# A change to a kernel

A Trainium2 kernel in Tile. Each change is traced through the code before it is run; then its result is given, and at the end why.

## The inputs

The reference program's inputs, by name, type and shape:

~~~text
x: float32 [4, 256, 128]
ctx_1024: float32 [4, 512, 128]
mask_BxS2_bk0: bool [4, 512]
mask_BxS2_bf1: bool [4, 512]
mask_1x1xSxS2_if1: int32 [1, 1, 256, 512]
L0_attn_W_qkv: float32 [128, 384]
L0_attn_b_qkv: float32 [384]
L0_attn_W_proj: float32 [128, 128]
L0_attn_b_proj: float32 [128]
L0_xattn_q_w: float32 [128, 128]
L0_xattn_q_b: float32 [128]
L0_xattn_kv_w: float32 [128, 256]
L0_xattn_kv_b: float32 [256]
L0_xattn_proj_w: float32 [128, 128]
L0_xattn_proj_b: float32 [128]
L0_ffn_gate_w: float32 [128, 32]
L0_ffn_shared_gate_w: float32 [128, 256]
L0_ffn_shared_up_w: float32 [128, 256]
L0_ffn_shared_down_w: float32 [256, 128]
L0_ffn_routed_gate_w: float32 [32, 128, 256]
L0_ffn_routed_up_w: float32 [32, 128, 256]
L0_ffn_routed_down_w: float32 [32, 256, 128]
L1_attn_Wqkv: float32 [384, 128]
L1_attn_Wout: float32 [128, 128]
L1_xattn_Wq: float32 [128, 128]
L1_xattn_bq: float32 [128]
L1_xattn_Wk: float32 [128, 128]
L1_xattn_bk: float32 [128]
L1_xattn_Wv: float32 [128, 128]
L1_xattn_bv: float32 [128]
L1_xattn_Wo: float32 [128, 128]
L1_xattn_bo: float32 [128]
L1_ffn_gate_w: float32 [8, 128]
L1_ffn_w1: float32 [8, 512, 128]
L1_ffn_w2: float32 [8, 128, 512]
L1_ffn_w3: float32 [8, 512, 128]
L2_attn_Wq: float32 [128, 128]
L2_attn_bq: float32 [128]
L2_attn_Wk: float32 [128, 128]
L2_attn_bk: float32 [128]
L2_attn_Wv: float32 [128, 128]
L2_attn_bv: float32 [128]
L2_attn_Wo: float32 [128, 128]
L2_attn_bo: float32 [128]
L2_xattn_gm: float32 [128]
L2_xattn_bm: float32 [128]
L2_xattn_gl: float32 [128]
L2_xattn_bl: float32 [128]
L2_xattn_Wq: float32 [128, 1024]
L2_xattn_Wk: float32 [128, 1024]
L2_xattn_Wv: float32 [128, 1024]
L2_xattn_Wo: float32 [1024, 128]
L2_ffn_gate_w: float32 [8, 128]
L2_ffn_w1: float32 [8, 128, 512]
L2_ffn_b1: float32 [8, 512]
L2_ffn_w2: float32 [8, 512, 128]
L2_ffn_b2: float32 [8, 128]
L3_attn_mask: bool [1, 1, 256, 256]
L3_attn_Wq_down: float32 [32, 128]
L3_attn_Wkv_down: float32 [32, 128]
L3_attn_Wq_up: float32 [128, 32]
L3_attn_Wk_up: float32 [128, 32]
L3_attn_Wv_up: float32 [128, 32]
L3_attn_Wout: float32 [128, 128]
L3_xattn_Wq: float32 [128, 128]
L3_xattn_bq: float32 [128]
L3_xattn_Wk: float32 [128, 128]
L3_xattn_bk: float32 [128]
L3_xattn_Wv: float32 [128, 128]
L3_xattn_bv: float32 [128]
L3_xattn_Wo: float32 [128, 128]
L3_xattn_bo: float32 [128]
L3_ffn_w1: float32 [512, 128]
L3_ffn_w2: float32 [128, 512]
~~~

## The kernel

This version passes the check below. Parts that the changes do not touch are left out, as marked.

~~~python
from contextlib import ExitStack, contextmanager
import numpy as np
import concourse.bass as bass
import concourse.tile as tile
from concourse import mybir
from concourse._compat import with_exitstack
F32 = mybir.dt.float32
BF16 = mybir.dt.bfloat16
U8 = mybir.dt.uint8
I32 = mybir.dt.int32
U32 = mybir.dt.uint32
AF = mybir.ActivationFunctionType
ALU = mybir.AluOpType
AX = mybir.AxisListType
PSUM = bass.MemoryType.PSUM
P = 128
B, S, D, H = 4, 256, 128, 16
NT = B * S // P
SK = 512
NKT = SK // P
HD = 8
SCALE8 = HD ** -0.5
# ... lines 23 to 29 stand in the diff
    p[..., :HD] = w.reshape(w.shape[0], 4, 4, HD)
    return p.reshape(w.shape[0], 512)
def _pad_bias(b):
    p = np.zeros((4, 4, 32), b.dtype)
    p[..., :HD] = b.reshape(4, 4, HD)
    return np.ascontiguousarray(p.reshape(4, P).T)
def _col(b):
    return b[:, None]
def _chunks(w):
    n = w.shape[0] // P
    return w.reshape(n, P, -1).transpose(1, 0, 2).reshape(P, -1)
def _cat(*parts):
    return np.ascontiguousarray(np.concatenate(parts, axis=1))
def _words(m):
    return np.ascontiguousarray(m).view(np.int32)
def _constants():
# ... lines 46 to 57 left out
    after = p[:, None] < p[None, :]
    upto = np.concatenate([after[:, :32], p[:, None] <= p[None, :32]], 1)
    parts = (ident, tril, m72, m4, iota, trig, gm, gs, p[:, None], after, upto)
    return _cat(*[a.astype(np.float32) for a in parts])
# ... lines 62 to 65 left out
def _layout(i):
# ... lines 67 to 69 left out
    a["ctx"] = f["ctx_1024"].reshape(B * SK, D)
    m = f["mask_BxS2_bk0"]
    a["mbk0"] = _words(m.reshape(1, B * SK))
    a["mbk0T"] = _words(m.reshape(B, NKT, P).transpose(2, 0, 1).reshape(P, B * NKT))
    m = f["mask_BxS2_bf1"]
    a["mbf1"] = _words(m.reshape(1, B * SK))
    a["mbf1T"] = _words(m.reshape(B, NKT, P).transpose(2, 0, 1).reshape(P, B * NKT))
    a["mif1"] = f["mask_1x1xSxS2_if1"].reshape(S, SK)
# ... lines 78 to 111 left out
    a["w3f"] = _cat(f["L3_ffn_w1"].T, _chunks(f["L3_ffn_w2"].T))
    a["rows"] = np.concatenate([
# ... lines 114 to 138 left out
def decoder(ctx: ExitStack, tc: tile.TileContext, dr, out):
    nc = tc.nc
    V, A, G, T = nc.vector, nc.scalar, nc.gpsimd, nc.tensor
    const = ctx.enter_context(tc.tile_pool(name="const", bufs=1))
    small = ctx.enter_context(tc.tile_pool(name="small", bufs=4))
# ... lines 144 to 146 left out
    psum = [None]
    def ps(tag):
        cols = 1024 if tag == "sc" else 512
        return psum[0].tile([P, cols], F32, tag=tag, name=tag, bufs=BANKS.get(tag, 2))
    @contextmanager
    def psum_pool(name):
        with tc.tile_pool(name=name, bufs=2, space=PSUM) as psum[0]:
            yield
    def load(name, dtype=F32, shape=None, src=None, pool=None, on=None):
        src = dr[name] if src is None else src
        shape = list(src.shape) if shape is None else shape
# ... lines 158 to 169 left out
    rows = load("rows", shape=[P, 12 * P], src=dr["rows"].to_broadcast([P, 12 * P]))
    cn = const.tile([P, B * NKT, D], F32, tag="cn", name="cn")
    nc.sync.dma_start(cn, dr["ctx"].rearrange("(t p) d -> p t d", p=P))
# ... lines 173 to 176 left out
    def row(n, m=1):
        return rows[:, n * P : (n + m) * P]
# ... lines 179 to 185 left out
    after = const.tile([P, P], BF16, tag="after", name="after")
# ... lines 187 to 192 left out
    G.memset(upto[:, P:], 10.0)
    V.tensor_copy(upto[:, :P], cst[:, _C_TRIL:_C_M72])
    onesb = const.tile([P, P], BF16, tag="onesb", name="onesb")
    G.memset(onesb, 1.0)
    iotab = const.tile([P, P], BF16, tag="iotab", name="iotab")
    V.tensor_copy(iotab, iota)
    V.tensor_copy(after, cst[:, _C_AFTER:_C_UPTO])
    V.tensor_copy(upto_bf, cst[:32, _C_UPTO:_C_END])
    slots = const.tile([32, 8], F32, tag="slots", name="slots")
    V.tensor_scalar(slots, iota[:32, :8], float(P), None, ALU.mult)
    halves = const.tile([P, 2], F32, tag="halves", name="halves")
    G.memset(halves, -0.5)
# ... lines 205 to 211 left out
    def normalise(srcs, dsts, on=None):
        n = len(srcs)
        mv = small.tile([P, 2, 2], F32, tag="mv", name="mv")
        for i, s in enumerate(srcs):
            st = small.tile([P, 6], F32, tag="st", name="st")
            V.bn_stats(st, s)
            V.bn_aggr(mv[:, i, :], st)
        ve = small.tile([P, 2], F32, tag="ve", name="ve")
        G.tensor_scalar(ve[:, :n], mv[:, :n, 1], EPS, None, ALU.add)
        rs = small.tile([P, 2], F32, tag="rs", name="rs")
        G.tensor_tensor(rs[:, :n], ve[:, :n], halves[:, :n], ALU.pow)
        for i, (s, d) in enumerate(zip(srcs, dsts)):
            (on or V).tensor_scalar(
                d, s, mv[:, i, 0:1], rs[:, i : i + 1], ALU.subtract, ALU.mult
            )
    def transposed(srcs, dst, move=evacuate, tag="pt"):
        for c in range(0, len(srcs), 4):
            some = srcs[c : c + 4]
            tp = ps(tag)
            for i, s in enumerate(some):
                T.transpose(tp[:, i * P : (i + 1) * P], s, ident)
            move(dst[:, c * P : (c + len(some)) * P], tp[:, : len(some) * P])
    def normalised_T(b, pool, dst=None, keep=None, tag="pt", on=None):
        if dst is None:
            dst = pool.tile([P, S], F32, tag="xnT", name="xnT", bufs=3)
        xn = []
        for i in range(2):
            n = keep[2 * b + i] if keep else pool.tile([P, D], F32, tag="xn", name="xn", bufs=4)
            xn.append(n)
        normalise([x[2 * b], x[2 * b + 1]], xn, on)
        transposed(xn, dst, tag=tag)
        return dst
    cT = const.tile([P, B * SK], F32, tag="cT", name="cT")
    def padded_queries(pool, ps_, bias, scale):
        qT = pool.tile([P, 4, S], F32, tag="qT", name="qT")
        pv = ps_.rearrange("p (g s) -> p g s", g=4)
        for g in range(4):
            V.tensor_scalar(qT[:, g, :], pv[:, g, :], bias[:, g : g + 1], scale, ALU.add, ALU.mult)
        return qT
    def project(w, rhs, n=4):
        acc = ps("sc")
        for g in range(n):
            T.matmul(
                acc[:, g * S : (g + 1) * S], lhsT=w[:, g * P : (g + 1) * P], rhs=rhs,
# ... lines 256 to 263 stand in the diff
        oT = pool.tile([P, P], F32, tag="oT", name="oT")
        transposed([o], oT)
        y = ps("ms")
        T.matmul(y[:, :P], lhsT=oT, rhs=wo, start=True, stop=True)
        V.tensor_tensor(x[t], x[t], y[:, :P], ALU.add)
    def divided(pool, po, n, d):
        pv = po[:, : n * (d + 1)].rearrange("p (h e) -> p h e", h=n)
        rd = small.tile([P, H], F32, tag="rd", name="rd")
        V.reciprocal(rd[:, :n], pv[:, :, d])
        o = pool.tile([P, n * d], F32, tag="o", name="o")
        V.tensor_tensor(
            o.rearrange("p (h d) -> p h d", h=n), pv[:, :, :d],
            rd[:, :n].unsqueeze(2).to_broadcast([P, n, d]), ALU.mult,
        )
        return o
    def probs_T(pool, p, n):
        blocks = []
        for c in range(0, n, 4):
            m = min(4, n - c)
            tp = ps("pt")
            for i in range(m):
                T.transpose(tp[:, i * P : (i + 1) * P], p[:, (c + i) * P : (c + i + 1) * P], ident)
            sb = pool.tile([P, 512], F32, tag="pT", name="pT", bufs=4)
            evacuate(sb[:, : m * P], tp[:, : m * P])
            blocks += [sb[:, i * P : (i + 1) * P] for i in range(m)]
        return blocks
    def add_bias(t, n):
        G.tensor_tensor(x[t], x[t], row(n), ALU.add)
    def attn_pool(st, name):
        return st.enter_context(tc.tile_pool(name=name, bufs=2))
    def key_mask(pool, name, keep):
        rows_ = pool.tile([P, B * SK // 4], I32, tag="mrow", name="mrow", bufs=1)
        nc.sync.dma_start(rows_, dr[name].to_broadcast([P, B * SK // 4]))
        cols = pool.tile([P, B * NKT // 4], I32, tag="mcol", name="mcol", bufs=1)
        nc.sync.dma_start(cols, dr[name + "T"])
        out = []
        for t, dtype in ((rows_, BF16), (cols, F32)):
            t = t.bitcast(U8)
            m = pool.tile(list(t.shape), dtype, tag=f"n{t.shape[1]}", name=f"n{t.shape[1]}", bufs=1)
            if keep:
                V.tensor_scalar(m, t, 0.0, NEG, ALU.is_equal, ALU.mult)
            else:
                V.tensor_scalar(m, t, NEG, None, ALU.mult)
            out.append(m)
        return out
    def spread(fns, start, end):
        n = len(fns)
        return [(start + (end - start) * (i + 0.5) / n, f) for i, f in enumerate(fns)]
    def call(f, *args):
        return lambda *more: f(*args, *more)
    class Unit:
        def __init__(u, b, nk, weights, prelude, context, q_bias=None, k_bias=None, v_bias=None,
                     rows_mask=None, row_mask=None, cols_mask=None, key_bias=None, clip=False):
            u.b, u.nk, u.weights, u.prelude, u.context = b, nk, weights, prelude, context
# ... lines 318 to 324 stand in the diff
            t = pool.tile([P, n_keys // P, H, 32], F32, tag=f"v{i}", name=f"v{i}", bufs=1)
            V.memset(t, 0.0)
            V.memset(t[:, :, :, HD : HD + 1], 1.0)
            vbuf.append(t)
            t = pool.tile([P, 2, 4, 32], BF16, tag=f"mp{i}", name=f"mp{i}", bufs=1)
            V.memset(t, 0.0)
            mbuf.append(t)
# ... lines 332 to 338 stand in the diff
            else:
                A.activation(q, acc, AF.Identity, bias=u.q_bias, scale=SCALE8)
            u.qm = pool.tile([P, 4, S], F32, tag="qm", name="qm", bufs=3)
# ... lines 342 to 348 stand in the diff
            else:
# ... lines 350 to 356 stand in the diff
                    start=True, stop=True,
                )
            src = vp[:, : u.nk].rearrange("p (t h d) -> p t h d", t=u.nkt, h=H)
            dst = u.v[:, : u.nkt, :, :HD]
            if u.v_bias is None:
                V.tensor_copy(dst, src)
            else:
                bias = u.v_bias.rearrange("p (h d) -> p h d", h=H)
# ... lines 365 to 370 stand in the diff
                sc = ps("s1").rearrange("p (h k) -> p h k", h=per)
                def mask(j=j, sc=sc):
                    T.matmul(
                        sc[:, 0, :], lhsT=onesb[32 * j : 32 * j + 1, :],
                        rhs=u.row_mask[32 * j : 32 * j + 1, :], start=True, stop=False,
                    )
                def score(i, r=r, sc=sc):
                    T.matmul(
                        sc[:, i, :], lhsT=u.qm[r, g + i, qt * P : (qt + 1) * P], rhs=u.kc[r, :],
                        start=u.row_mask is None, stop=True,
                    )
                def read(j=j, sc=sc):
                    if u.rows_mask is None:
                        V.tensor_reduce(u.mx[:, qt, j, g : g + per], sc, AX.X, ALU.max)
                        return
                    for i in range(per):
                        junk = pool.tile([P, SK], BF16, tag="junk", name="junk")
                        V.tensor_tensor_reduce(
                            junk[:, : u.nk], sc[:, i, :], u.rows_mask(qt), 1.0, -3e38, ALU.add,
                            ALU.max, accum_out=u.mx[:, qt, j, g + i : g + i + 1],
                        )
                steps = [call(score, i) for i in range(per)]
                if u.row_mask is not None:
                    steps = [mask] + steps
                head.append(steps[0])
                tail += steps[1:]
                reads.append(read)
            return [], head, tail, reads
        def parts(u):
            mp = mbuf[u.n % 2]
            V.tensor_copy(mp[:, :, :, 0:4], u.mx)
            r1 = small.tile([P, 2, 4, 4], F32, tag="r1", name="r1")
# ... lines 403 to 409 stand in the diff
                )
            u.mT = pool.tile([P, S], BF16, tag="mT", name="mT")
            evacuate(u.mT, tp[:, :S])
        def columns_of(u, gp, kt, half):
            first = kt * P if u.clip else 0
            masks, heads, reads = [], [[], [], []], []
            for j, r in row_tiles(half):
                sc = ps("s1").rearrange("p (g q) -> p g q", g=2)[:, :, first:]
# ... lines 418 to 422 left out
                def less(i, j=j, sc=sc):
                    r = slice(32 * j, 32 * j + 12)
                    T.matmul(
                        sc[:, i, :], lhsT=selg[r, gp + i, :], rhs=u.mT[r, :],
                        start=u.cols_mask is None and i == 0, stop=False,
                    )
                def score(r=r, sc=sc):
                    T.matmul(
                        sc, lhsT=u.kc[r, kt * P : (kt + 1) * P], rhs=u.qm[r, gp : gp + 2, first:],
                        start=u.clip, stop=True,
                    )
                def read(j=j, sc=sc):
                    p = u.pr[gp, kt, j] = pool.tile([P, 2, S], F32, tag="pr", name="pr", bufs=12)
                    dst = p[:, :, first:]
                    if u.clip:
                        cl = pool.tile([P, 2, S], F32, tag="cl", name="cl", bufs=4)[:, :, first:]
                        V.scalar_tensor_tensor(
                            cl, sc, -10.0,
                            upto[:, : S - first].unsqueeze(1).to_broadcast([P, 2, S - first]),
# ... lines 442 to 444 left out
                    elif u.key_bias is None:
# ... lines 446 to 448 left out
                if u.cols_mask is not None:
                    masks.append(mask)
                if not u.clip:
                    heads[0].append(call(less, 0))
                    heads[1].append(call(less, 1))
                heads[2].append(score)
                reads.append(read)
            return masks, heads[0] + heads[1] + heads[2], [], reads
        def weighted(u, gp, kt, i):
            if kt + i == 0:
                u.po[gp] = ps("o1").rearrange("p (g q) -> p g q", g=2)
            first = kt * P if u.clip else 0
            for j in range(4):
                T.matmul(
                    u.po[gp][32 * j : 32 * j + 32, i, first:], lhsT=u.v[:, kt, 4 * j + gp + i, :],
                    rhs=u.pr[gp, kt, j][:, i, first:], start=kt + i == 0, stop=kt + i == u.nkt,
                )
            if kt + i == u.nkt:
                u.os = pool.tile([P, 2, S], F32, tag="os", name="os")
                A.copy(u.os, u.po[gp])
# ... lines 469 to 475 stand in the diff
                    T.transpose(tp[:, n * P : (n + 1) * P], u.os[:, i, qt * P : (qt + 1) * P], ident)
            tv = tp.rearrange("p (t g j d) -> p t g j d", t=2, g=2, j=4)
            rd = small.tile([P, 2, 2, 4], F32, tag="rd4", name="rd4")
            V.reciprocal(rd, tv[:, :, :, :, HD])
            for qt in range(2):
                V.tensor_tensor(
                    u.on[:, qt, :, gp : gp + 2, :].rearrange("p j g d -> p g j d"),
                    tv[:, qt, :, :, :HD],
                    rd[:, qt].unsqueeze(3).to_broadcast([P, 2, 4, HD]), ALU.mult,
                )
# ... lines 486 to 495 stand in the diff
                    rhs=u.weights[3], start=True, stop=True,
                )
            V.tensor_tensor(
                xs[:, 2 * u.b : 2 * u.b + 2, :], xs[:, 2 * u.b : 2 * u.b + 2, :],
                y[:, :S].rearrange("p (t d) -> p t d", t=2), ALU.add,
            )
        def prelude(u):
            return [call(f, u) for f in u.prelude] + [call(queries, u), call(keys, u)]
# ... lines 504 to 510 stand in the diff
        def beat(*steps):
            made = [f(half) for f, half in steps]
            for k in range(3):
                for m in made:
                    for f in m[k]:
                        f()
# ... lines 517 to 549 stand in the diff
                gp, kt = 2 * (i // u.nkt), i % u.nkt
                at = (i + 1) / len(columns) + 1.01 * step
                late += [(at, call(weighted, u, gp, kt, 0)), (at + step, call(weighted, u, gp, kt, 1))]
                if kt == u.nkt - 1:
                    late += [(at + 2 * step, call(divided_by_sums, u, gp))]
            at = late[-1][0]
            late += [(at + step, call(transposed_result, u)), (at + 2 * step, call(added, u))]
            return spread(out, 0.0, 1.0), late, step
        def run(items):
            for _, f in sorted(items, key=lambda i: i[0]):
# ... lines 560 to 573 stand in the diff
            own, late, step = back(n)
            run(own + front(n) + carried + [i for i in late if i[0] < 1.0])
            following = 1.0
            if n + 1 < len(units):
                following = units[n].nkt / units[n + 1].nkt
            carried = [((at - 1.0) * following, f) for at, f in late if at >= 1.0]
        run(carried)
    def scaled(pool, bias):
        t = pool.tile([P, 1], F32, tag="qb", name="qb", bufs=2)
        V.tensor_scalar(t, bias, SCALE8, None, ALU.mult)
        return t
    def self_units(pool, w, biased, clip, first_row):
# ... lines 586 to 592 stand in the diff
        return [
            Unit(
                b, S, [w[:, i * P : (i + 1) * P] for i in range(4)], [source],
                lambda u, i: u.source[:, i * P : (i + 1) * P], clip=clip,
                **dict(q_bias=q_bias, k_bias=w[:, 513:514], v_bias=row(first_row)) if biased else {},
            )
            for b in range(B)
        ]
# ... lines 601 to 607 stand in the diff
            u.key_source = cT[:, u.b * SK : (u.b + 1) * SK]
            context(u.b)
        return [
            Unit(
                b, SK, [w[:, i * P : (i + 1) * P] for i in range(4)], [source, key_source],
                lambda u, i: u.key_source[:, i * P : (i + 1) * P],
                q_bias=q_bias, k_bias=w[:, 513:514], v_bias=row(first_row),
                **{k: m(b) for k, m in masks.items()},
            )
            for b in range(B)
        ]
    def low_rank_units(pool, w, **masks):
# ... lines 620 to 627 stand in the diff
            u.source, u.key_source = u.latent[0:32, :], u.latent[32:64, :]
        weights = [up[0:32, 0:128], up[32:64, 0:128], up[32:64, 128:256], w[:, 64:192]]
        return [
            Unit(
                b, S, weights, [source], lambda u, i: u.latent[32:64, i * P : (i + 1) * P], **masks
            )
            for b in range(B)
        ]
    def all_normalised_T(pool, keep=None, tag="pt"):
        xnT = pool.tile([P, NT * P], F32, tag="xnT", name="xnT", bufs=1)
        for b in range(B):
            normalised_T(b, pool, dst=xnT[:, b * S : (b + 1) * S], keep=keep, tag=tag)
        return xnT
    def logits_of(pool, xnT, w, n, tag="ms"):
        lp = ps(tag)
        for t in range(NT):
            T.matmul(
                lp[:, t * n : (t + 1) * n], lhsT=xnT[:, t * P : (t + 1) * P], rhs=w,
# ... lines 646 to 648 left out
        A.copy(lg, lp[:, : NT * n].rearrange("p (t e) -> p t e", t=NT))
        return lg
    def top(pool, lg, k):
        mx = pool.tile([P, NT, 8], F32, tag="mx", name="mx", bufs=1)
        ix = pool.tile([P, NT, 8], U32, tag="ix", name="ix", bufs=1)
        n = lg.shape[2]
        for t in range(NT):
            V.max(mx[:, t, :], lg[:, t, :])
            V.max_index(ix[:, t, :], mx[:, t, :], lg[:, t, :])
# ... lines 658 to 660 left out
        for i in range(k):
# ... lines 662 to 666 left out
            hot.append(oh)
        return mx, hot
    def blocks_of(pool, hots, size, widths):
        n_e = hots[0].shape[2]
        n = len(hots) * NT
        hb = pool.tile([P, n, n_e], BF16, tag="hb", name="hb", bufs=1)
        for i, h in enumerate(hots):
            V.tensor_copy(hb[:, i * NT : (i + 1) * NT, :], h)
        sums = small.tile([P, 32], F32, tag="hsum", name="hsum")[:, :n_e]
        V.tensor_reduce(sums, hb.rearrange("p t e -> p e t"), AX.X, ALU.add)
        sumsb = small.tile([P, 32], BF16, tag="hsumb", name="hsumb")[:, :n_e]
        V.tensor_copy(sumsb, sums)
        count = ps("t")[:n_e, :1]
        T.matmul(count, lhsT=sumsb, rhs=onesb[:, :1], start=True, stop=True)
        rank = ps("g")[:, : n * n_e]
        T.matmul(rank, lhsT=after, rhs=hb.rearrange("p t e -> p (t e)"), start=True, stop=False)
# ... lines 683 to 688 left out
        cs = small.tile([32, 1], F32, tag="cs", name="cs")[:n_e]
        V.tensor_copy(cs, count)
        nb = small.tile([32, 8], F32, tag="nb", name="nb")[:n_e]
        V.tensor_scalar(nb, slots[:n_e], cs, None, ALU.is_lt)
        V.tensor_reduce(cs, nb, AX.X, ALU.add)
        nbb = small.tile([32, P], BF16, tag="nbb", name="nbb")[:n_e]
        V.tensor_scalar(nbb, onesb[:n_e], cs, None, ALU.mult)
        cum = ps("t")[:, :64]
        T.matmul(cum, lhsT=nbb, rhs=upto_bf[:n_e], start=True, stop=True)
        base = small.tile([P, 32], F32, tag="base", name="base")[:, :n_e]
        V.tensor_scalar(base, cum[:, :n_e], float(P), None, ALU.mult)
        to = pool.tile([P, n, n_e], F32, tag="to", name="to", bufs=1)
        V.tensor_tensor(
            to, rank.rearrange("p (t e) -> p t e", t=n),
            base.unsqueeze(1).to_broadcast([P, n, n_e]), ALU.add,
        )
        V.tensor_tensor(to, to, hb, ALU.mult)
        slot = small.tile([P, 16], F32, tag="slot", name="slot")[:, :n]
        V.tensor_reduce(slot, to, AX.X, ALU.add)
        index = small.tile([P, 16], I32, tag="index", name="index", bufs=1)[:, :n]
        V.tensor_copy(index, slot)
        split = small.tile([P, 2, 16], I32, tag="split", name="split")[:, :, :n]
# ... lines 711 to 756 left out
    def mixture(pool, n_e, hots, weights, rows_, wh, wd, activate, biases=None):
# ... lines 758 to 765 left out
        groups = [range(b, min(b + 4, size)) for b in range(0, size, 4)]
# ... lines 767 to 779 left out
        def rows_T(b):
            tp = ps("t")[:, :P]
# ... lines 782 to 799 left out
        def turned(b):
            tp = ps("t")
# ... lines 802 to 862 left out
        unsettled.extend(call(settle, b) for b in range(B))
# ... lines 864 to 876 left out
    def ffn0(wh):
        with ExitStack() as st:
# ... lines 879 to 881 left out
            xnT = all_normalised_T(pool, keep=[xn[:, t, :] for t in range(NT)], tag="t")
# ... lines 883 to 916 left out
    def ffn1(wh, wd):
        with ExitStack() as st:
            pool = expert_pools(st, "ffn1")
            xn = pool.tile([P, NT, D], F32, tag="xna", name="xna", bufs=1)
            xnT = all_normalised_T(pool, keep=[xn[:, t, :] for t in range(NT)], tag="t")
            mx, hots = top(pool, logits_of(pool, xnT, gates[:, 32:40], 8, tag="t"), 2)
# ... lines 923 to 934 left out
    def ffn2():
        with ExitStack() as st:
# ... lines 937 to 949 left out
            xnT = all_normalised_T(pool, keep=[xn[:, t, :] for t in range(NT)], tag="t")
# ... lines 951 to 954 left out
            pr = pool.tile([P, NT, 8], F32, tag="pr", name="pr", bufs=1)
# ... lines 956 to 960 left out
            mx, hots = top(pool, pr, 2)
# ... lines 962 to 975 left out
    def strided_attention():
        w = w1x
        nj = SK // 16
        with ExitStack() as st:
# ... lines 980 to 983 left out
            kp = ps("ms")
# ... lines 985 to 999 left out
            vp = ps("ms")
# ... lines 1001 to 1023 left out
            for b in range(B):
                xnT = normalised_T(b, pool)
                qT = padded_queries(pool, project(w[:, 0:512], xnT), w[:, 1280:1284], SCALE8)
                for qt in range(2):
# ... lines 1028 to 1044 left out
                    po = ps("ms")
# ... lines 1046 to 1051 left out
    def linear_attention():
        w = w2a
        with ExitStack() as st:
            pool = attn_pool(st, "l2a")
            aT = pool.tile([P, S, B], F32, tag="aT", name="aT", bufs=1)
            for b in range(B):
                settle()
                xnT = normalised_T(b, pool)
                feats, vals = [], []
                for i in range(2):
                    pp = ps("ms")
                    T.matmul(
                        pp[:, :384], lhsT=xnT[:, i * P : (i + 1) * P], rhs=w[:, 0:384],
# ... lines 1065 to 1067 left out
                    V.tensor_tensor(
                        qk.rearrange("p h d -> p (h d)"), pp[:, :256], row(6, 2), ALU.add
                    )
                    v = pool.tile([P, H, HD + 1], F32, tag="v", name="v", bufs=4)
                    G.memset(v[:, :, HD : HD + 1], 1.0)
                    V.tensor_tensor(
                        v[:, :, :HD], pp[:, 256:384].rearrange("p (h d) -> p h d", h=H),
                        row(8).rearrange("p (h d) -> p h d", h=H), ALU.add,
                    )
                    m = small.tile([P, 32], F32, tag="m32", name="m32")
                    V.tensor_reduce(m, qk, AX.X, ALU.max)
                    V.tensor_tensor(
                        qk, qk, m.unsqueeze(2).to_broadcast([P, 32, HD]), ALU.subtract
                    )
                    A.activation(qk, qk, AF.Exp)
                    r = small.tile([P, 32], F32, tag="r32", name="r32")
                    V.tensor_reduce(r, qk, AX.X, ALU.add)
                    V.reciprocal(r, r)
                    V.tensor_tensor(qk, qk, r.unsqueeze(2).to_broadcast([P, 32, HD]), ALU.mult)
                    cq = pool.tile([P, 32, HD], F32, tag="cq", name="cq")
                    V.tensor_scalar(cq, qk, -1.0, 1.0, ALU.mult, ALU.add)
                    f = pool.tile([P, 2, 2, H, 2, HD], F32, tag="f", name="f", bufs=4)
                    for br, src in enumerate((qk, cq)):
                        for s in range(2):
                            for z in range(2):
# ... lines 1093 to 1095 left out
                                if z == 0:
                                    G.tensor_scalar(dst, part, c, None, ALU.mult)
                                else:
                                    V.tensor_scalar(dst, part, c, None, ALU.mult)
                    feats.append(f.rearrange("p z b h s d -> p z b (h s d)"))
                    vals.append(v)
                kvp = ps("ms")
# ... lines 1103 to 1113 left out
                V.tensor_tensor(
                    kv, kvp[:, :288].rearrange("p (n c) -> p n c", n=4),
                    m72.unsqueeze(1).to_broadcast([P, 4, 72]), ALU.mult,
                )
                for i in range(2):
# ... lines 1119 to 1121 left out
                    po = ps("ms")
                    for n in range(4):
                        T.matmul(
                            po[:, n * 72 : (n + 1) * 72], lhsT=fT[:, n * P : (n + 1) * P],
                            rhs=kv[:, n, :], start=True, stop=True,
                        )
                    pv = po[:, :288].rearrange("p (h e) -> p h e", h=32)
                    z = small.tile([P, 32], F32, tag="z32", name="z32")
                    V.tensor_scalar(z, pv[:, :, HD], 1e-6, None, ALU.max)
                    V.reciprocal(z, z)
                    o2 = pool.tile([P, 2, P], F32, tag="o2", name="o2")
                    V.tensor_tensor(
                        o2.rearrange("p b (h d) -> p (b h) d", h=H), pv[:, :, :HD],
                        z.unsqueeze(2).to_broadcast([P, 32, HD]), ALU.mult,
                    )
                    o = pool.tile([P, P], F32, tag="o", name="o")
                    V.tensor_tensor(o, o2[:, 0, :], o2[:, 1, :], ALU.add)
# ... lines 1139 to 1144 stand in the diff
                y = ps("ms")
                T.matmul(
                    y[:, :P], lhsT=flat[:, t * P : (t + 1) * P], rhs=w[:, 384:512],
                    start=True, stop=True,
                )
                V.tensor_tensor(x[t], x[t], y[:, :P], ALU.add)
    def latent_attention():
        w = w2x
        hd = 64
        nk = SK + S
        nkt = nk // P
        gm, bm, gl, bl = (w[:, 4096 + i : 4097 + i] for i in range(4))
        units = [(b, f) for b in range(B) for f in range(2)]
        hrow = [slice(0, hd), slice(hd, P)]
        with ExitStack() as st:
# ... lines 1160 to 1163 left out
            G.memset(nought, 0.0)
            lbuf = []
            for i in range(2):
                t = pool.tile([P, 2, 2, hd], BF16, tag=f"lp{i}", name=f"lp{i}", bufs=1)
                G.memset(t, 0.0)
                lbuf.append(t)
            kvT, kT, qT, v, lT, oT = {}, {}, {}, {}, {}, {}
            def gained(gain, bias):
                return lambda d, s: V.tensor_scalar(d, s, gain, bias, ALU.mult, ALU.add)
            def norms(b):
                kvT[b] = pool.tile([P, nk], F32, tag="kvT", name="kvT")
                cl = [pool.tile([P, D], F32, tag="xn", name="xn", bufs=6) for _ in range(4)]
                for i in range(0, 4, 2):
                    normalise([cn[:, 4 * b + i, :], cn[:, 4 * b + i + 1, :]], cl[i : i + 2])
                transposed(cl, kvT[b][:, :SK], gained(gm, bm), tag="f")
# ... lines 1179 to 1181 left out
                transposed(xl, kvT[b][:, SK:], gained(gl, bl), tag="f")
            def keys_and_queries(u, c):
                b, f = units[u]
                wc = slice((4 * f + c) * P, (4 * f + c + 1) * P)
                wq, wk = w[:, 0:1024][:, wc], w[:, 1024:2048][:, wc]
# ... lines 1187 to 1189 left out
                T.matmul(kp, lhsT=wk, rhs=kvT[b][:, :SK], start=True, stop=True)
                evacuate(k[:, :SK], kp)
                kp = ps("f")
                T.matmul(kp[:, :S], lhsT=wk, rhs=kvT[b][:, SK:], start=True, stop=True)
                T.matmul(kp[:, S:], lhsT=wq, rhs=kvT[b][:, SK:], start=True, stop=True)
                evacuate(k[:, SK:], kp[:, :S])
                A.activation(q, kp[:, S:], AF.Copy, scale=SCALE64)
            def values_of(u, kt):
# ... lines 1198 to 1200 left out
                vp = ps("f")
                T.matmul(
                    vp, lhsT=kvT[b][:, kt * P : (kt + 1) * P],
                    rhs=w[:, 2048 + 512 * f : 2048 + 512 * (f + 1)], start=True, stop=True,
                )
                evacuate(v[u][:, kt, :], vp)
            tops = {}
            def rows_of(u, c, step):
                b, f = units[u]
                if c == 0 and step == 0:
# ... lines 1211 to 1213 left out
                if step == 0:
                    tops["mx"] = small.tile([P, 2, 2, 2], F32, tag="mxl", name="mxl")
# ... lines 1216 to 1219 left out
                mx, ss = tops["mx"], tops["sc"]
                ntop, total = tops[u]
                sc = [ps("f") for _ in range(2)]
                if step == 0:
# ... lines 1224 to 1254 left out
            def parts(u):
                ntop, total = tops[u]
                ls = small.tile([P, 2, 2, 4], F32, tag="mx", name="mx")
                A.activation(ls, total, AF.Ln)
                V.tensor_tensor(ls, ls, ntop, ALU.subtract)
                mp = lbuf[u % 2]
# ... lines 1261 to 1265 left out
                tp = psum[0].tile([P, 1024], BF16, tag="f", name="f", bufs=3)
# ... lines 1267 to 1272 left out
            pr, po = {}, {}
            def probabilities(u, g, kt):
# ... lines 1275 to 1289 left out
                for h in range(2):
                    p = pr[u, g, kt, h] = pool.tile([P, 2, S], F32, tag="pr", name="pr", bufs=6)
                    if kt < NKT:
                        A.activation(
                            p, sc[h], AF.Exp, bias=neg1T[:, NKT * b + kt : NKT * b + kt + 1]
# ... lines 1295 to 1297 left out
            def weighted(u, g, kt):
                b, f = units[u]
                if kt == 0:
                    po[u, g] = ps("o").rearrange("p (c q) -> p c q", c=2)
                for i in range(2):
                    for h in range(2):
                        n = 2 * (2 * g + i) + h
                        T.matmul(
                            po[u, g][hrow[h], i, :], lhsT=v[u][:, kt, n * hd : (n + 1) * hd],
                            rhs=pr[u, g, kt, h][:, i, :], start=kt + i == 0, stop=kt + i == nkt,
                        )
                if kt == nkt - 1:
                    if g == 0:
                        oT[u] = pool.tile([P, 4, S], F32, tag="oT", name="oT", bufs=3)
                    V.tensor_copy(oT[u][:, 2 * g : 2 * g + 2, :], po[u, g])
            def project_out(u, qt):
                b, _ = units[u]
                y = ps("f")
                for c in range(8):
                    T.matmul(
                        y[:, :P], lhsT=oT[u - 1 + c // 4][:, c % 4, qt * P : (qt + 1) * P],
                        rhs=w[:, 3072 + c * P : 3072 + (c + 1) * P], start=c == 0, stop=c == 7,
                    )
                V.tensor_tensor(x[2 * b + qt], x[2 * b + qt], y[:, :P], ALU.add)
# ... lines 1322 to 1326 left out
            def front(u):
                out = []
                if u + 1 < len(units):
                    out += spread(all_of(rows_of, u + 1, range(4), range(3)), 0.0, 0.75)
                    out += [(0.76, lambda: parts(u + 1))]
                    out += spread(all_of(values_of, u + 1, range(nkt)), 0.1, 0.95)
                if u + 2 < len(units):
                    if u % 2 == 0:
                        out += [(0.05, lambda: norms(units[u + 2][0]))]
                    out += spread(all_of(keys_and_queries, u + 2, range(4)), 0.2, 1.0)
                return out
            def back(u):
                turns = [(g, kt) for g in range(2) for kt in range(nkt)]
                fns = []
                for i, (g, kt) in enumerate(turns):
                    fns.append(lambda g=g, kt=kt: probabilities(u, g, kt))
                    late = (u, *turns[i - 1]) if i else (u - 1, 1, nkt - 1)
                    if late[0] >= 0:
                        fns.append(lambda a=late: weighted(*a))
                    if i in (1, 2) and u and units[u - 1][1] == 1:
                        fns.append(lambda qt=i - 1: project_out(u - 1, qt))
                return spread(fns, 0.0, 1.0)
            def run(items):
                for _, f in sorted(items, key=lambda i: i[0]):
# ... lines 1351 to 1353 left out
                keys_and_queries(0, c)
            first = spread(all_of(rows_of, 0, range(4), range(3)), 0.0, 0.9)
            first += spread(all_of(values_of, 0, range(nkt)), 0.0, 1.0)
            first += spread(all_of(keys_and_queries, 1, range(4)), 0.0, 1.0)
            run(first + [(0.9, lambda: parts(0))])
            for u in range(len(units)):
                run(back(u) + front(u))
            u = len(units) - 1
# ... lines 1362 to 1394 stand in the diff
                V.tensor_scalar(am, am, EPS, None, ALU.max)
                sc = small.tile([P, 1], F32, tag="qs", name="qs")
                V.reciprocal(sc, am)
                V.tensor_scalar(sc, sc, 127.0, None, ALU.mult)
                un = small.tile([P, 1], F32, tag="un", name="un")
                V.reciprocal(un, sc)
                V.tensor_tensor(un, un, ws[:, m : m + 1], ALU.mult)
                q = pool.tile([P, n * P], F32, tag=f"q{n}", name=f"q{n}")
                V.tensor_scalar(q, src, sc, MAGIC, ALU.mult, ALU.add)
                V.tensor_scalar(q, q, MAGIC + 127.0, MAGIC - 128.0, ALU.min, ALU.max)
                qT = pool.tile([P, n * P], BF16, tag=f"qT{n}", name=f"qT{n}")
                transposed(
                    [q[:, i * P : (i + 1) * P] for i in range(n)], qT,
                    lambda d, s: V.tensor_scalar(d, s, MAGIC, None, ALU.subtract),
                )
                return qT, un
            for t in range(NT):
# ... lines 1412 to 1415 left out
                T.matmul(hp, lhsT=qT, rhs=wq[0], start=True, stop=True)
                h = pool.tile([P, 512], F32, tag="h", name="h")
                A.activation(h, hp, AF.Gelu, scale=un)
                qT, un = quantise(h, 4, 1)
                y = ps("ms")
                for ic in range(4):
                    T.matmul(
                        y[:, :P], lhsT=qT[:, ic * P : (ic + 1) * P],
                        rhs=wq[1][:, ic * P : (ic + 1) * P], start=ic == 0, stop=ic == 3,
                    )
# ... lines 1426 to 1432 stand in the diff
        mi = pool.tile([P, n, k], I32, tag="mi", name="mi", bufs=1)
        nc.sync.dma_start(mi, dr[name].rearrange("(t p) k -> p t k", p=P))
        src = mi.bitcast(U8) if words else mi
        m = pool.tile(list(src.shape), BF16, tag=f"n{name}", name=f"n{name}", bufs=1)
        V.tensor_scalar(m, src, 0.0, NEG, ALU.is_equal, ALU.mult)
        return m
    def layer_0(wh):
        with ExitStack() as st:
# ... lines 1441 to 1447 left out
            units += cross_units(
                pool, w0x, 2, context_T,
                row_mask=lambda b: neg0[:, b * SK : (b + 1) * SK],
                key_bias=lambda b: lambda kt: neg0T[:, NKT * b + kt : NKT * b + kt + 1],
            )
            woven(pool, units, SK)
    def layer_1(loads):
        with ExitStack() as st:
# ... lines 1456 to 1458 left out
            units[2].prelude.append(loads)
            woven(pool, units, S)
    def layer_3():
        with ExitStack() as st:
# ... lines 1463 to 1465 left out
            mf, mfT = added_mask(pool, "mif1", 2, False), added_mask(pool, "mif1T", NKT, False)
# ... lines 1467 to 1473 left out
            woven(pool, units, SK)
# ... lines 1475 to 1482 left out
    late = ctx.enter_context(tc.tile_pool(name="late", bufs=1))
    w = {}
    with tc.tile_pool(name="e1", bufs=1) as experts:
        def loads(u):
            for k in ("w1x", "e1h", "e1d", "w2a", "w2x", "w3a", "w3x", "w3f"):
                w[k] = load(k, pool=experts if k[0] == "e" else late, on=A)
        layer_1(loads)
        w1x, w2a, w2x, w3a, w3x, w3f = (w[k] for k in ("w1x", "w2a", "w2x", "w3a", "w3x", "w3f"))
# ... lines 1491 to 1499 left out
def kernel(**inputs):
# ... lines 1501 to 1504 left out
    dr = {
        k: nc.dram_tensor(f"in_{k}", a.shape, mybir.dt.from_np(a.dtype), kind="ExternalInput").ap()
# ... lines 1507 to 1513 left out
~~~

## The check

Each version is built for the chip and then run in the instruction-level simulator with its race detector on. The run must end, and the outputs must be finite and agree with the reference within bounds. A version can fail by a data race, a semaphore race, a deadlock, NaN or inf, wrong values, a read of memory that it has not written, or a refusal by the build. The simulator fills memory that was never written with NaN and refuses most reads of bytes that still belong to an earlier tile. Tile gives a tile its slot at its first write; tiles of one tag take their slots in the order in which the code first writes them, while other ready work may be reordered; a deadlock over slots is found when the kernel is built.

## Change 1, to the kernel above

~~~diff
--- before.py
+++ after.py
@@ -23,7 +23,7 @@
 SCALE64 = 64 ** -0.5
 EPS = 1e-5
 NEG = -1e30
-BANKS = {"s1": 5, "o1": 1, "f": 3, "s": 4, "o": 1, "g": 4}
+BANKS = {"s1": 7, "o1": 1, "f": 3, "s": 4, "o": 1, "g": 4}
 MAGIC = 12582912.0
 def _pad_heads(w):
     p = np.zeros((w.shape[0], 4, 4, 32), w.dtype)
@@ -256,8 +256,8 @@
                 start=True, stop=True,
             )
         return acc
-    def product(lhsT, rhs):
-        acc = ps("ms")[:, : rhs.shape[1]]
+    def product(lhsT, rhs, tag):
+        acc = ps(tag)[:, : rhs.shape[1]]
         T.matmul(acc, lhsT=lhsT, rhs=rhs, start=True, stop=True)
         return acc
     def finish(pool, t, o, wo):
@@ -318,7 +318,7 @@
             u.q_bias, u.k_bias, u.v_bias = q_bias, k_bias, v_bias
             u.rows_mask, u.row_mask, u.cols_mask = rows_mask, row_mask, cols_mask
             u.key_bias, u.clip, u.nkt = key_bias, clip, nk // P
-            u.pr, u.po = {}, {}
+            u.mx, u.pr, u.po = None, {}, {}
     def woven(pool, units, n_keys):
         vbuf, mbuf = [], []
         for i in range(2):
@@ -332,7 +332,7 @@
         def row_tiles(half):
             return [(j, slice(32 * j, 32 * j + 32)) for j in (2 * half, 2 * half + 1)]
         def queries(u):
-            acc = product(u.weights[0], u.source)
+            acc = product(u.weights[0], u.source, "s1")
             q = pool.tile([P, S], F32, tag="q", name="q")
             if u.q_bias is None:
                 A.activation(q, acc, AF.Copy, scale=SCALE8)
@@ -342,7 +342,7 @@
             for g in range(4):
                 G.tensor_scalar(u.qm[:, g, :], q, gmask[:, g : g + 1], None, ALU.mult)
         def keys(u):
-            acc = product(u.weights[1], u.key_source)
+            acc = product(u.weights[1], u.key_source, "s1")
             u.kc = pool.tile([P, u.nk], F32, tag="kc", name="kc", bufs=3)
             if u.k_bias is None:
                 A.copy(u.kc, acc)
@@ -350,7 +350,7 @@
                 A.activation(u.kc, acc, AF.Identity, bias=u.k_bias)
         def values(u):
             u.v = vbuf[u.n % 2]
-            vp = ps("ms")
+            vp = ps("s1")
             for i in range(u.nkt):
                 T.matmul(
                     vp[:, i * P : (i + 1) * P], lhsT=u.context(u, i), rhs=u.weights[2],
@@ -365,6 +365,8 @@
                 for i in range(u.nkt):
                     V.tensor_tensor(dst[:, i], src[:, i], bias, ALU.add)
         def rows_of(u, qt, g, half):
+            if u.mx is None:
+                u.mx = small.tile([P, 2, 4, 4], F32, tag="mx", name="mx")
             per = 512 // u.nk
             head, tail, reads = [], [], []
             for j, r in row_tiles(half):
@@ -403,7 +405,7 @@
             V.tensor_tensor(r1, u.mx, mp[:, :, :, 0:4], ALU.subtract)
             V.tensor_copy(mp[:, :, :, 4:8], r1)
             V.tensor_tensor(mp[:, :, :, 8:12], r1, mp[:, :, :, 4:8], ALU.subtract)
-            tp = psum[0].tile([P, 1024], BF16, tag="ms", name="ms")
+            tp = psum[0].tile([P, 1024], BF16, tag="s1", name="s1", bufs=BANKS["s1"])
             for qt in range(2):
                 T.transpose(
                     tp[:, qt * P : (qt + 1) * P], mp[:, qt].rearrange("p j c -> p (j c)"), identb
@@ -469,7 +471,7 @@
         def divided_by_sums(u, gp):
             if gp == 0:
                 u.on = pool.tile([P, 2, 4, 4, HD], F32, tag="on", name="on")
-            tp = ps("ms")
+            tp = ps("s1")
             for qt in range(2):
                 for i in range(2):
                     n = 2 * qt + i
@@ -486,10 +488,10 @@
         def transposed_result(u):
             u.oT = pool.tile([P, S], F32, tag="oT", name="oT")
             transposed(
-                [u.on[:, qt].rearrange("p j g d -> p (j g d)") for qt in range(2)], u.oT, tag="ms"
+                [u.on[:, qt].rearrange("p j g d -> p (j g d)") for qt in range(2)], u.oT, tag="s1"
             )
         def added(u):
-            y = ps("ms")
+            y = ps("s1")
             for qt in range(2):
                 T.matmul(
                     y[:, qt * P : (qt + 1) * P], lhsT=u.oT[:, qt * P : (qt + 1) * P],
@@ -504,7 +506,6 @@
         def groups_of_rows(u):
             if u.clip:
                 return []
-            u.mx = small.tile([P, 2, 4, 4], F32, tag="mx", name="mx")
             return [call(rows_of, u, qt, g) for qt in range(2) for g in range(0, 4, 512 // u.nk)]
         def groups_of_columns(u):
             return [call(columns_of, u, gp, kt) for gp in (0, 2) for kt in range(u.nkt)]
@@ -517,33 +518,43 @@
             for pair in zip(*[m[3] for m in made]):
                 for f in pair:
                     f()
+        def halved(groups):
+            return [(f, h) for f in groups for h in range(2)]
         def beats(columns, rows):
-            both = min(len(columns), len(rows))
+            columns, rows = [(f, 1 - h) for f, h in columns], list(rows)
+            more = abs(len(columns) - len(rows)) // 2
+            most = max(len(columns), len(rows)) - more
             out = []
-            for n in range(both):
-                out += [(call(beat, (rows[n], h), (columns[n], 1 - h))) for h in range(2)]
-            rest = [call(beat, (f, 0), (f, 1)) for f in columns[both:] + rows[both:]]
-            if rest:
-                n = len(out) / len(rest)
-                mixed = []
-                for i, f in enumerate(rest):
-                    mixed += out[round(i * n) : round((i + 1) * n)] + [f]
-                out = mixed
+            for n in range(most):
+                if (n + 1) * more // most > n * more // most:
+                    longer = max(columns, rows, key=len)
+                    out.append(call(beat, longer.pop(0), longer.pop(0)))
+                else:
+                    out.append(call(beat, rows.pop(0), columns.pop(0)))
+            assert not columns and not rows
+            return out
+        LEAD = 2
+        def rows_in(n):
+            out = []
+            if n + 1 < len(units):
+                out += halves_of_rows[n + 1][LEAD:]
+            if n + 2 < len(units):
+                out += halves_of_rows[n + 2][:LEAD]
             return out
         def front(n):
             out = []
+            lead = LEAD / (2 * len(groups_of_columns(units[n])))
             if n + 2 < len(units):
-                out += spread(prelude(units[n + 2]), 0.05, 0.8)
+                out += spread(prelude(units[n + 2]), 0.0, 0.95 - lead)
             if n + 1 < len(units):
-                out += [(0.75, call(values, units[n + 1]))]
+                out += [(0.6, call(values, units[n + 1]))]
                 if not units[n + 1].clip:
-                    out += [(1.0, call(parts, units[n + 1]))]
+                    out += [(1.001 - lead, call(parts, units[n + 1]))]
             return out
         def back(n):
             u = units[n]
             columns = groups_of_columns(u)
-            rows = groups_of_rows(units[n + 1]) if n + 1 < len(units) else []
-            out = beats(columns, rows)
+            out = beats(halved(columns), rows_in(n))
             step = 1.0 / len(out)
             late = []
             for i in range(len(columns)):
@@ -560,14 +571,17 @@
                 f()
         for n, u in enumerate(units):
             u.n = n
+        halves_of_rows = [halved(groups_of_rows(u)) for u in units]
         for f in prelude(units[0]) + [call(values, units[0])]:
             f()
         first = []
         if len(units) > 1:
-            first += spread(prelude(units[1]), 0.0, 1.0)
+            first += spread(prelude(units[1]), 0.0, 0.8)
+        rows = halves_of_rows[0] + halves_of_rows[1][:LEAD]
+        lead = LEAD / max(len(rows), 1)
+        first += spread(beats([], rows), 0.0, 1.0)
         if not units[0].clip:
-            first += spread(beats([], groups_of_rows(units[0])), 0.0, 1.0)
-            first += [(1.0, call(parts, units[0]))]
+            first += [(1.001 - lead, call(parts, units[0]))]
         run(first)
         carried = []
         for n in range(len(units)):
@@ -586,7 +600,7 @@
         q_bias = scaled(pool, w[:, 512:513]) if biased else None
         def source(u):
             settle()
-            u.source = u.key_source = normalised_T(u.b, pool, tag="ms", on=G)
+            u.source = u.key_source = normalised_T(u.b, pool, tag="s1", on=G)
             if biased:
                 add_bias(2 * u.b, first_row + 1)
                 add_bias(2 * u.b + 1, first_row + 1)
@@ -601,7 +615,7 @@
     def cross_units(pool, w, first_row, context, **masks):
         q_bias = scaled(pool, w[:, 512:513])
         def source(u):
-            u.source = normalised_T(u.b, pool, tag="ms", on=G)
+            u.source = normalised_T(u.b, pool, tag="s1", on=G)
             add_bias(2 * u.b, first_row + 1)
             add_bias(2 * u.b + 1, first_row + 1)
         def key_source(u):
@@ -620,8 +634,8 @@
         up = w[:, 192:448]
         def source(u):
             settle()
-            xnT = normalised_T(u.b, pool, tag="ms", on=G)
-            lp = ps("ms")
+            xnT = normalised_T(u.b, pool, tag="s1", on=G)
+            lp = ps("s1")
             T.matmul(lp[:64, :S], lhsT=w[:, 0:64], rhs=xnT, start=True, stop=True)
             u.latent = pool.tile([64, S], F32, tag="lat", name="lat", bufs=3)
             evacuate(u.latent, lp[:64, :S])
@@ -1139,6 +1153,7 @@
                     tp = ps("pt")
                     T.transpose(tp[:, :P], o, ident)
                     V.tensor_copy(aT[:, i * P : (i + 1) * P, b], tp[:, :P])
+            wq3.extend(ternary_weights(pool))
             flat = aT.rearrange("p l b -> p (l b)")
             for t in range(NT):
                 add_bias(t, 9)
@@ -1362,33 +1377,37 @@
             weighted(u, 1, nkt - 1)
             for qt in range(2):
                 project_out(u, qt)
+    wq3 = []
+    def ternary_weights(pool):
+        ones = pool.tile([P, P], F32, tag="ones", name="ones", bufs=1)
+        G.memset(ones, 1.0)
+        sums = small.tile([P, 2], F32, tag="sums", name="sums")
+        for m in range(2):
+            V.tensor_reduce(
+                sums[:, m : m + 1], w3f[:, m * 512 : (m + 1) * 512], AX.X, ALU.add,
+                apply_absolute_value=True,
+            )
+        tot = ps("ms")
+        T.matmul(tot[:, 0:2], lhsT=ones, rhs=sums, start=True, stop=True)
+        ws = late.tile([P, 2], F32, tag="ws", name="ws")
+        V.tensor_scalar(ws, tot[:, 0:2], 1.0 / (P * 512), EPS, ALU.mult, ALU.max)
+        wr = small.tile([P, 2], F32, tag="wr", name="wr")
+        V.reciprocal(wr, ws)
+        wq = []
+        for m in range(2):
+            q = pool.tile([P, 512], F32, tag="wt", name="wt", bufs=1)
+            V.tensor_scalar(
+                q, w3f[:, m * 512 : (m + 1) * 512], wr[:, m : m + 1], MAGIC, ALU.mult, ALU.add
+            )
+            V.tensor_scalar(q, q, MAGIC + 1.0, MAGIC - 1.0, ALU.min, ALU.max)
+            qb = late.tile([P, 512], BF16, tag=f"wq{m}", name=f"wq{m}")
+            V.tensor_scalar(qb, q, MAGIC, None, ALU.subtract)
+            wq.append(qb)
+        return wq, ws
     def quantised_ffn():
         with ExitStack() as st:
             pool = st.enter_context(tc.tile_pool(name="l3f", bufs=3))
-            ones = pool.tile([P, P], F32, tag="ones", name="ones", bufs=1)
-            G.memset(ones, 1.0)
-            sums = small.tile([P, 2], F32, tag="sums", name="sums")
-            for m in range(2):
-                V.tensor_reduce(
-                    sums[:, m : m + 1], w3f[:, m * 512 : (m + 1) * 512], AX.X, ALU.add,
-                    apply_absolute_value=True,
-                )
-            tot = ps("ms")
-            T.matmul(tot[:, 0:2], lhsT=ones, rhs=sums, start=True, stop=True)
-            ws = small.tile([P, 2], F32, tag="ws", name="ws")
-            V.tensor_scalar(ws, tot[:, 0:2], 1.0 / (P * 512), EPS, ALU.mult, ALU.max)
-            wr = small.tile([P, 2], F32, tag="wr", name="wr")
-            V.reciprocal(wr, ws)
-            wq = []
-            for m in range(2):
-                q = pool.tile([P, 512], F32, tag="wt", name="wt", bufs=2)
-                V.tensor_scalar(
-                    q, w3f[:, m * 512 : (m + 1) * 512], wr[:, m : m + 1], MAGIC, ALU.mult, ALU.add
-                )
-                V.tensor_scalar(q, q, MAGIC + 1.0, MAGIC - 1.0, ALU.min, ALU.max)
-                qb = pool.tile([P, 512], BF16, tag=f"wq{m}", name=f"wq{m}", bufs=1)
-                V.tensor_scalar(qb, q, MAGIC, None, ALU.subtract)
-                wq.append(qb)
+            wq, ws = wq3
             def quantise(src, n, m):
                 am = small.tile([P, 1], F32, tag="am", name="am")
                 V.tensor_reduce(am, src, AX.X, ALU.max, apply_absolute_value=True)
@@ -1426,7 +1445,7 @@
                 V.scalar_tensor_tensor(x[t], y[:, :P], un, x[t], ALU.mult, ALU.add)
     def context_T(b):
         transposed(
-            [cn[:, NKT * b + i, :] for i in range(NKT)], cT[:, b * SK : (b + 1) * SK], tag="ms"
+            [cn[:, NKT * b + i, :] for i in range(NKT)], cT[:, b * SK : (b + 1) * SK], tag="s1"
         )
     def added_mask(pool, name, n, words):
         k = dr[name].shape[1]
~~~

### Trace

1. The hunks in order.
- `BANKS["s1"]` goes from 5 to 7.
- `product` takes a tag. `queries`, `keys`, `values`, `parts`, `divided_by_sums`, `transposed_result`, `added`, the three `source` functions and `context_T` move from PSUM tag "ms" to "s1".
- `u.mx` starts as None and is created at the first `rows_of` call.
- `beats` is rewritten over halves. `LEAD = 2` moves two row halves of unit n+2 into trip n. The times of prelude, `values` and `parts` change.
- `ternary_weights` is lifted out of `quantised_ffn` and called in `linear_attention`. `ws`, `wq0`, `wq1` go to pool `late`; "ones" and "wt" go to pool l2a.

2. PSUM banks. The Trainium skill, page "PSUM — Partial Sum Buffer", gives 8 banks of 2 KiB per partition. Before: s1 5 + o1 1 + ms 2 = 8. After: s1 7 + o1 1 = 8, provided no "ms" tile remains in the woven pools. Every printed "ms" use in `woven` and the unit builders is converted. The bf16 tile `[P, 1024]` is 2048 bytes and passes `bufs=BANKS["s1"]`, the same count as `ps`. The bodies of `settle` and lines 418 to 422 are left out.

3. Slots of "s1". A beat makes two steps of two row tiles, four tiles, and issues all reads before it returns. The other "s1" tiles are read out in the call that makes them. Four of seven slots are needed at once, so no cycle forms inside a call.

4. Which units are clipped, and can `halves_of_rows[1]` or `beats` fail while tracing? The callers are left out. Counts of halves: a self unit (nk 256, per 2, nkt 2) has 8 row halves and 8 column halves; a cross unit (nk 512, per 1, nkt 4) has 16 and 16; a clipped unit has 0 row halves. `rows_in` gives (len − 2) + 2 where units n+1 and n+2 both have row halves, and always an even count.
- Columns 8, rows 8: more 0, most 8, eight mixed beats.
- Columns 8, rows 16: more 4, most 12. `(n+1)*4//12` steps at n = 2, 5, 8, 11. At n = 2 columns hold 6 and rows 14, so rows are popped twice; at n = 11 columns hold 0 and rows 2. Total rows 8 + 8 = 16, columns 8.
- Columns 16, rows 14 (last-but-one cross unit): more 1, most 15; the double beat is n = 14 with columns 2, rows 0.
- Columns 8, rows 2: more 3, most 5; doubles at n = 1, 3, 4 take 6 columns, mixed beats n = 0, 2 take 2 of each.
- Rows 0: more = most, every beat is double.
The assert holds in each of these.

5. Does `parts(n+1)` come after the last row half of unit n+1? Columns 8, rows 8: beats sit at (i+0.5)/8; unit n+1's six halves occupy i = 0..5, the last at 0.6875. lead = 2/(2·4) = 0.25, `parts` at 0.751. Columns 8, rows 16: of the 16 halves, the lead ones are 14 and 15. Row pops per beat run 1,1,2 repeated, so after n = 10 fourteen are gone; n = 10 sits at 0.875, later than 0.751. This case needs care: trip n is a self unit, unit n+1 the first cross unit with 14 halves left, unit n+2 a cross unit with 2.

6. Following that case. In `layer_0`, `units += cross_units(...)` appends four cross units to a list built in lines 1441 to 1447, and `woven(pool, units, SK)` runs them together. With four self units first, trip 3 has `units[3]` with nkt 2, `groups_of_columns` of length 4, lead = 0.25. `parts(units[4])` is traced at 0.751. Beats sit at (n+0.5)/12: n = 8 at 0.708, n = 9 at 0.792, n = 10 at 0.875. Cumulative row pops: 1, 2, 4, 5, 6, 8, 9, 10, 12 after n = 8. `rows_in(3)` starts at index 2 of unit 4's halves, so indices 2..13 are done by 0.751 and indices 14 and 15 are not. These are group 7, qt = 1, g = 3, halves 0 and 1, which write `u.mx[:, 1, j, 3:4]` for j = 0..3.

7. The read. `parts` opens with `V.tensor_copy(mp[:, :, :, 0:4], u.mx)`, the whole `[P, 2, 4, 4]` tile. At 0.751 the elements `u.mx[:, 1, :, 3]` have no writer traced yet, and `u.mx` is a fresh tile of tag "mx" in `small` with no memset. Both the writers in `read` and this copy are VectorE instructions; the dependencies follow trace order, so the later writes are ordered after the read. The copy reads bytes this tile has not written. Tag "mx" has 4 slots. Unclipped self units 0 to 3 would fill all four, and unit 4 would reuse unit 0's slot: a refused read of an earlier tile's bytes. Clipped self units take no "mx" slot; unit 4 then has a fresh slot.

8. Does clipping change the count? Trip 3 still has 8 column halves and rows 14 + 2 = 16; the lead halves of unit 4 ran in trip 2. The schedule of step 6 is the same. Whether the first four units are self units is in left-out lines; `context_T` as a per-batch prelude and `woven(..., SK)` after `+=` show a non-empty list ahead of the cross units, and both other builders use nk = S. `layer_3` also calls `woven` with SK.

9. Lead halves against the prelude of unit n+2. Prelude is spread over 0 to 0.70 for self trips; with three calls `keys` sits at 0.583. With columns 8, rows 8 the lead beats are at 0.81 and 0.94, after it. With unit n+1 clipped and n+2 unclipped (columns 8, rows 2), the mixed beats are n = 0 at 0.1 and n = 2 at 0.5. Trip 2 with units 3 clipped and 4 cross would call `rows_of(units[4])` at 0.1: its `score` reads `u.qm`, not yet set, since `queries` of four prelude calls sits at 0.7·2.5/4 = 0.44. That raises an attribute error in tracing. It needs a clipped unit directly before an unclipped one; the `clip` arguments are left out.

10. `values(n+1)` at 0.6 writes `vbuf[(n+1)%2]`, last read by carried `weighted` of unit n−1 at up to about (1.01+1)·step = 0.25, times `following` at most 2, giving 0.5. It precedes 0.6.

11. `wq3` and `late` exist before `linear_attention` runs, `w3f` is loaded in `layer_1`, `wq3.extend((wq, ws))` gives two items for `wq, ws = wq3`. "wt" with one slot is consumed before m = 1 writes. `late` grows by about 2 KiB; the total cannot be formed.

12. Weighing. The early `parts` at the self-to-cross transition is fixed by trace order and occurs on every schedule, in layer 0. The tracing error of step 9 would come first but depends on an unseen clip order. Whether the slot is fresh or reused, the access itself is a read of bytes that this tile has not written. The forecast is a failure at `V.tensor_copy(mp[:, :, :, 0:4], u.mx)` for unit 4.

Verdict before the run: it reads memory that it has not written, or goes out of bounds (chance of passing: 5 in 100).

### Result

The version read memory that it had not written, or went out of bounds.

~~~text
RuntimeError: Attempt to read data for sbuf tensor mx_1064 (id: 160) accessed memory that's potentially conflicting with
  - mx_188 (line 369, id: 47)
~~~

## Trying a fix

Steps 6 and 7 found this: `mx_1064` is likely unit 4's `u.mx`, and `mx_188`, made at line 369, unit 0's in the same slot. Last-but-one trips slip too (beat 13 at 0.9, `parts` 0.876). `parts` must follow the counted last own half.

~~~diff
--- before.py
+++ after.py
@@ -525,5 +525,5 @@
             more = abs(len(columns) - len(rows)) // 2
             most = max(len(columns), len(rows)) - more
-            out = []
+            out, left = [], []
             for n in range(most):
                 if (n + 1) * more // most > n * more // most:
@@ -532,6 +532,7 @@
                 else:
                     out.append(call(beat, rows.pop(0), columns.pop(0)))
+                left.append(len(rows))
             assert not columns and not rows
-            return out
+            return out, left
         LEAD = 2
         def rows_in(n):
@@ -549,12 +550,15 @@
             if n + 1 < len(units):
                 out += [(0.6, call(values, units[n + 1]))]
-                if not units[n + 1].clip:
-                    out += [(1.001 - lead, call(parts, units[n + 1]))]
             return out
         def back(n):
             u = units[n]
             columns = groups_of_columns(u)
-            out = beats(halved(columns), rows_in(n))
+            out, left = beats(halved(columns), rows_in(n))
             step = 1.0 / len(out)
+            ready = []
+            if n + 1 < len(units) and not units[n + 1].clip:
+                ahead = len(halves_of_rows[n + 2][:LEAD]) if n + 2 < len(units) else 0
+                done = sum(k > ahead for k in left) + 1
+                ready = [(done * step, call(parts, units[n + 1]))]
             late = []
             for i in range(len(columns)):
@@ -566,5 +570,5 @@
             at = late[-1][0]
             late += [(at + step, call(transposed_result, u)), (at + 2 * step, call(added, u))]
-            return spread(out, 0.0, 1.0), late, step
+            return spread(out, 0.0, 1.0) + ready, late, step
         def run(items):
             for _, f in sorted(items, key=lambda i: i[0]):
@@ -580,5 +584,5 @@
         rows = halves_of_rows[0] + halves_of_rows[1][:LEAD]
         lead = LEAD / max(len(rows), 1)
-        first += spread(beats([], rows), 0.0, 1.0)
+        first += spread(beats([], rows)[0], 0.0, 1.0)
         if not units[0].clip:
             first += [(1.001 - lead, call(parts, units[0]))]
~~~

With `done` counted from `left`, `parts` stands half a step after the beat that takes the last own half: 11/12 at the transition, 14/15 in last-but-one trips. All lie below 1.0, so `mT` precedes the next unit's columns. The opening trip was already ordered. Slot counts stay; the main risk is a fault hidden behind this one, in slots or in the lifted weights, and passing is likelier than not. Chance of passing: 85 in 100.

The patched version passed the check.

The pass confirms that tracing `parts` behind the counted last own half cures the fault; the patched version was not run on a chip. No run tested the last-but-one trips separately, and which units the message names remains likely only. The patch keeps `LEAD` and the halves but, at the transition and in last-but-one trips, leaves less room after `parts`. The opening trip still uses `1.001 - lead`, in order for 8 or 16 rows; it could use `left` too.

## Why change 1 failed

A whole-tile read must be traced after each slice write whose value it needs, since Tile orders accesses as traced. The check states the rule for the reused slot: it refuses most reads of an earlier tile's bytes. Before the change `parts` ran at 1.0, behind every beat.

A chip would use a stale maximum. `divided_by_sums` likely cancels that shift unless the exponential overflows or underflows, so harm is unsettled (not run).

The trace in hindsight. Steps 6 and 7 decided it and hold: 12 row pops by 0.708, `parts` at 0.751, a whole-tile copy of `u.mx`. The unit order in steps 6, 8 and 12 rested on left-out lines, as did the bank total in step 2.

The message settles step 7's doubt: the slot was reused, not fresh. Reaching the simulator shows that step 9's attribute error does not occur and that 8 banks sufficed. The patched version keeps that prelude timing. Step 5 did not test `parts` against columns 16, rows 14, nor columns 8, rows 6, so it missed the early read for the last unit. Step 10's 0.25 is not an upper bound: where clipped units follow each other a trip has four beats, and 2.01 steps are about 0.50, which still precedes `values` at 0.6.

To carry over. When a software-pipelined schedule moves a consumer to a time given by a formula, compute the time of its last producer for every kind of trip: equal counts, unequal counts and the final unit. The consumer must be traced after every write whose value it needs.
